# A change to a kernel

A Trainium2 kernel in raw Bass. Each change is traced through the code before it is run; then its result is given, and at the end why.

## The inputs

The reference program's inputs, by name, type and shape:

~~~text
x: float32 [2048, 512]
adj: float32 [2048, 2048]
L0_gnn_adj_scaling_factor: float32 []
L0_gnn_weight: float32 [512, 512]
L0_gnn_wgt_alpha: float32 []
L0_gnn_act_alpha: float32 []
L0_gnn_act_alpha2: float32 []
L1_gnn_W1: float32 [512, 64]
L1_gnn_W2: float32 [64, 64]
L1_gnn_W3: float32 [512, 64]
L1_gnn_U1_0: float32 [512, 512]
L1_gnn_U1_1: float32 [512, 512]
L1_gnn_U2_0: float32 [512, 512]
L1_gnn_U2_1: float32 [512, 512]
L1_gnn_gamma: float32 [512]
L1_gnn_beta: float32 [512]
~~~

## The kernel

This version passes the check below. Parts that the changes do not touch are left out, as marked.

~~~python
import numpy as np
import concourse.bass as bass
from concourse import mybir
from contextlib import ExitStack
F32, F16, I32 = mybir.dt.float32, mybir.dt.float16, mybir.dt.int32
ALU, ACT, AX = mybir.AluOpType, mybir.ActivationFunctionType, mybir.AxisListType
P = 128
N, D, DA = 2048, 512, 64
T = N // P
KC = D // P
G = 4
NG = T // G
CH = 512
NC = N // CH
ROUND = 12582912.0
EPS = 1e-5
SX, SW, SA, SV = 2.0 ** 10, 2.0 ** 8, 2.0 ** 10, 2.0 ** 8
LOG_SE = 13 * float(np.log(2.0))
# ... lines 19 to 23 left out
BISECT = 42
NEVER = 0
# ... lines 26 to 31 stand in the diff
    def __call__(self, ins, behind=0):
        self.n += 1
        ins.then_inc(self.sem, 1)
        self.eng.wait_ge(self.sem, self.base + self.n - behind)
    def free(self, ins):
        self.n += 1
        ins.then_inc(self.sem, 1)
def build(nc, x, adjT, scal, w, W1T, W2, W3, U10, U11, U20, U21, gamma, beta, out):
    ctx = ExitStack()
    with ctx:
        def sb(name, shape, dt):
            return ctx.enter_context(nc.sbuf_tensor(name, shape, dt))
        def bank(name):
            return ctx.enter_context(nc.psum_tensor(name, [P, CH], F32))
        def sem(name):
            return ctx.enter_context(nc.semaphore(name))
        def dram(name, shape, dt):
            return nc.dram_tensor(name, shape, dt, kind="Internal").ap()
        adj_parts = dram("adj_parts", [T, P, 2, N], F16)
        x_parts = dram("x_parts", [T, P, 2, D], F16)
        v_parts = dram("v_parts", [T, P, 2, D], F16)
        xu10_d = dram("xu10_d", [T, P, D], F32)
        z0_d = dram("z0_d", [T, P, D], F32)
        z1_d = dram("z1_d", [T, P, D], F32)
        x1_d = dram("x1_d", [T, P, D], F32)
        u21_d = dram("u21_d", [P, KC, 2, D], F16)
        XR = sb("XR", [P, T, 2, D], F16)
        VR = sb("VR", [P, T, 2, D], F16)
        x_all = XR[:, :, :, :].rearrange("p t h d -> p t (h d)").bitcast(F32)
        E = sb("E", [P, 2 * G, N], F32)
        Phh = sb("Phh", [P, N], F16)
        Plz = sb("Plz", [P, N], F16)
        Khl = sb("Khl", [P, 2, N], F16)
        EC = sb("EC", [P, 2, 2, CH], F16)
        ET = sb("ET", [P, 2, T, P], F16)
        AT = sb("AT", [P, 2, T, P], F16)
# ... lines 68 to 70 left out
        gam = sb("gam", [P, D], F32)
        bet = sb("bet", [P, D], F32)
        XF = sb("XF", [P, D], F32)
# ... lines 74 to 76 left out
        UO = sb("UO", [P, D], F32)
        RT = sb("RT", [P, D], F32)
        VHL = sb("VHL", [P, 2, D], F16)
        AD = sb("AD", [P, D], F32)
        ident = sb("ident", [P, P], F16)
        id_sa = sb("id_sa", [P, P], F16)
# ... lines 83 to 85 left out
        sc = sb("sc", [P, 32], F32)
        mv = sb("mv", [P, T, 2], F32)
# ... lines 88 to 94 stand in the diff
        lq = sb("lq", [P, 2 * G, NC], F32)
        tot = sb("tot", [P, 2 * G], F32)
        nmx = sb("nmx", [P, 2 * G], F32)
        g4 = sb("g4", [P, 32, G], F32)
        gi2 = sb("gi2", [P, 4, G], I32)
        WSQ = sb("WSQ", [P, D], mybir.dt.bfloat16)
        u0 = sb("u0", [P, G], F32)
        w8 = sb("w8", [P, G, 8], F32)
        pre = sb("pre", [P, G, 9], F32)
# ... lines 104 to 112 stand in the diff
        raw = E[:, 4:6, :]
        misc = E[:, 6, :].rearrange("p (a d) -> p a d", a=4)
# ... lines 115 to 125 left out
        TB = [bank("TB0"), bank("TB1")]
        AB, RB, XB, UB = bank("AB"), bank("RB"), bank("XB"), bank("UB")
# ... lines 128 to 133 left out
        s_raw, s_ah, s_al, s_mm2, s_atout, s_x1, s_x1out, s_var, s_pow = [sem(n) for n in (
            "s_raw", "s_ah", "s_al", "s_mm2", "s_atout", "s_x1", "s_x1out", "s_var", "s_pow")]
        s_xf, s_xh, s_xl, s_xout, s_xT, s_xTc, s_u, s_ue, s_uout, s_v, s_ve, s_vh, s_vl, s_vout, \
            s_pk, s_pkc, s_pklo = [sem(n) for n in (
                "s_xf", "s_xh", "s_xl", "s_xout", "s_xT", "s_xTc", "s_u", "s_ue", "s_uout",
                "s_v", "s_ve", "s_vh", "s_vl", "s_vout", "s_pk", "s_pkc", "s_pklo")]
        s_lf, s_lfree, s_lc, s_max, s_exp, s_gvar, s_gsig, s_lnu, s_u0, s_unres, s_any, s_kept = [
            sem(n) for n in ("s_lf", "s_lfree", "s_lc", "s_max", "s_exp", "s_gvar", "s_gsig", "s_lnu",
                             "s_u0", "s_unres", "s_any", "s_kept")]
        s_eh, s_el, s_ecfree, s_tf, s_tfree, s_et, s_a = [sem(n) for n in (
# ... lines 144 to 168 stand in the diff
            sp.dma_start(sc[:, 0:4], scal.partition_broadcast(P)).then_inc(s_scal, 16)
            sp.dma_start(x_all, x.rearrange("(t p) d -> p t d", p=P)).then_inc(s_xin, 16)
# ... lines 171 to 174 left out
            sp.dma_start(gam[:, :], gamma.partition_broadcast(P)).then_inc(s_gb, 16)
            sp.dma_start(bet[:, :], beta.partition_broadcast(P)).then_inc(s_gb, 16)
# ... lines 177 to 186 left out
            def x_store(n, t):
                sp.wait_ge(s_xl, n + 1 + OPEN)
                sp.dma_start(x_parts[t], XHL[:, :, :]).then_inc(s_xout, 16)
# ... lines 190 to 213 left out
            post0_stores(T - 2)
            l0_stores(T - 1)
# ... lines 216 to 259 stand in the diff
                sp.wait_ge(s_uout, 16 * T * (s + 1) + OPEN)
                sp.wait_ge(s_atout, 16 * T)
                sp.wait_ge(s_x1out, 16 * T + OPEN)
                sp.wait_ge(s_u21out, 16)
# ... lines 264 to 278 stand in the diff
            for x_ in opened:
                pool.sem_inc(x_, OPEN)
            q.memset(ident[:, :], 0.0).then_inc(s_ident, 1)
            q.memset(id_sa[:, :], 0.0).then_inc(s_ident, 1)
# ... lines 283 to 287 left out
            q.memset(mean_w[:, :], 1.0 / P).then_inc(s_const, 1)
# ... lines 289 to 296 stand in the diff
            q.tensor_tensor(sc[:, 11:12], sc[:, 10:11], powc[:, 0, 0:1], ALU.pow).then_inc(s_wscale, 1)
            pool.wait_ge(s_lnvar, 1)
            q.tensor_tensor(rstd[:, :], rstd[:, :], powc[:, 0, :], ALU.pow).then_inc(s_lnpow, 1)
            for n in range(4):
                pool.wait_ge(s_upart_h, n + 1)
                q.tensor_tensor(u_parts[n][:, :, 1, :], u_raw, u_parts[n][:, :, 0, :],
                                ALU.subtract).then_inc(s_upart_l, 1)
            def x_lo(n):
# ... lines 305 to 314 stand in the diff
                pool.wait_ge(s_pklo, 2 * n + 2 + OPEN)
            def v_lo(m):
                pool.wait_ge(s_vh, m + 1)
                q.tensor_tensor(VHL[:, 1, :], RT[:, :], VHL[:, 0, :], ALU.subtract).then_inc(s_vl, 1)
            def l0(t):
                pool.wait_ge(s_var, t + 1)
                q.tensor_tensor(sc[:, 14:15], sc[:, 13:14], powc[:, 0, 0:1], ALU.pow).then_inc(s_pow, 1)
            l0(0)
            x_lo(0)
# ... lines 324 to 394 stand in the diff
            pe.wait_ge(s_ident, 6)
            pe.wait_ge(s_const, 5)
            pe.wait_ge(s_vmean, 1)
            mm(LB[0][:, 0:2], mean_w[:, :], sc[:, 5:7], start=True, stop=True).then_inc(s_wstat, 1)
# ... lines 399 to 467 left out
            def logits(s, g):
                pe.wait_ge(s_pklo, 2 * T * (s + 1) + OPEN)
                with pe.Fori(g * G, g * G + G) as t:
                    for c in range(NC):
                        if s + g == 0:
                            pe.wait_ge(s_x1, T)
                        m = NC * (t + s * T) + c
                        if s or g:
                            pe.wait_ge(s_lc, m - 1 + OPEN)
                        elif c >= 2:
                            pe.wait_ge(s_lc, NC * t + c - 1 + OPEN)
                        else:
                            pe.wait_ge(s_lc, NC * t + OPEN)
# ... lines 481 to 534 stand in the diff
                        mm(UB[:, :], id_sw[:, :], XR[:, t, 0, :], start=True, stop=False)
                        mm(UB[:, :], id_sw[:, :], XR[:, t, 1, :], start=False, stop=False)
                    i = three(UB[:, :], xh, xl, lambda k: UW[:, k, 0, :], lambda k: UW[:, k, 1, :], first=(s == 1))
# ... lines 538 to 545 stand in the diff
            for n in range(4):
                act.wait_ge(s_uin, 16 * (n + 1))
                a(u_raw, u_raw, ACT.Copy, scale=SW).then_inc(s_uscaled, 1)
                act.wait_ge(s_uscaled, n + 1)
                a(u_parts[n][:, :, 0, :], u_raw, ACT.Copy).then_inc(s_upart_h, 1)
                with act.Fori(n * T // 4, (n + 1) * T // 4) as t:
                    act.wait_ge(s_xqT, t + 1 + OPEN)
                    act.wait_ge(s_mm1, t + OPEN)
                    a(XT[:, 0, :, :].rearrange("p k c -> p (k c)"), xb16[:, 0:D], ACT.Copy).then_inc(s_xqTc, 1)
# ... lines 555 to 567 left out
            def pk(n, s, t):
                act.wait_ge(s_pk, n + 1)
                act.wait_ge(s_pklo, 2 * n + OPEN)
                a(PKf[:, :], XB[:, 0:2 * P], ACT.Copy, scale=SV / (SX * SW)).then_inc(c_act, 1)
                a(Phh[:, bass.ts(t, P)], XB[:, 0:P], ACT.Copy, scale=SV / (SX * SW)).then_inc(c_act, 1)
                a(Khl[:, s, bass.ts(t, P)], XB[:, P:2 * P], ACT.Copy, scale=SV / (SX * SW)).then_inc(s_pkc, 1)
            def v_hi(m, stored):
                act.wait_ge(s_vout, 16 * stored + OPEN)
                a(VHL[:, 0, :], RT[:, :], ACT.Copy).then_inc(s_vh, 1)
# ... lines 577 to 601 left out
            def logits(s, g):
                gq = s * NG + g
                if gq == 1:
                    act.wait_ge(s_x1out, 16 * T + OPEN)
                for t in range(G):
                    qq, slot = gq * G + t, (gq % 2) * G + t
                    if gq >= 2:
                        act.wait_ge(s_el, NC * (qq - 2 * G + 1))
                    for c in range(NC):
                        act.wait_ge(s_lf, NC * qq + c + 1)
                        a(E[:, slot, c * CH:(c + 1) * CH], LB[c % 2][:, :], ACT.Copy, scale=1.0 / (SV * SV),
                          accum_out=ls[:, slot, c:c + 1]).then_inc(c_act, 1)
                        act.wait_ge(s_lc, NC * qq + c + OPEN)
                        a(WSQ[:, :], LB[c % 2][:, :], ACT.Square, scale=1.0 / (SV * SV),
                          accum_out=lq[:, slot, c:c + 1]).then_inc(s_lc, 1)
                for t in range(G):
                    qq, slot = gq * G + t, (gq % 2) * G + t
                    act.wait_ge(s_max, qq + 1)
                    a(E[:, slot, :], E[:, slot, :], ACT.Exp, bias=nmx[:, slot:slot + 1],
                      accum_out=tot[:, slot:slot + 1]).then_inc(s_exp, 1)
# ... lines 622 to 692 stand in the diff
            ch = Chain(dve, c_dve)
# ... lines 694 to 786 left out
            def row(k):
                return g4[:, k, :]
            def pair(k):
                return g4[:, k:k + 2, :]
# ... lines 791 to 819 left out
            def rank_equals(e, t):
# ... lines 821 to 841 left out
                v.scalar_tensor_tensor(cnt[k], e, thr, cnt[k], ALU.is_equal, ALU.mult)
# ... lines 843 to 851 stand in the diff
                ct(v.tensor_scalar(pair(MEAN), pair(MEAN), 1.0 / N, None, ALU.mult))
                ct(v.tensor_tensor(row(A1), row(MEAN), row(MEAN), ALU.mult))
                ct(v.tensor_tensor(row(VAR), row(MSQ), row(A1), ALU.subtract))
# ... lines 855 to 862 stand in the diff
                ct(v.tensor_tensor(row(A1), row(MEAN), row(VAR), ALU.add))
# ... lines 864 to 869 stand in the diff
                dve.wait_ge(s_u0, gq + 1)
                ct(v.tensor_copy(row(U), u0[:, :]))
                for it in range(SEARCH_N):
                    for slot, t in tiles:
                        if it == 0:
                            dve.wait_ge(s_exp, G * gq + t + 1)
# ... lines 876 to 882 stand in the diff
                                                   row(TGT), ALU.mult, ALU.add))
                    ct.free(v.copy_predicated(pair(HI), gi2[:, 0:2, :], pair(U)))
# ... lines 885 to 897 left out
                    elif it < SEARCH_N - 1:
# ... lines 899 to 901 left out
                        ct(v.tensor_tensor(row(A1), row(A1), row(A2), ALU.mult))
                        ct(v.tensor_scalar(row(A1), row(A1), 0.02, 0.98, ALU.max, ALU.min))
# ... lines 904 to 909 stand in the diff
                    ct.free(v.tensor_copy(pre[:, t, 0:1], g4[:, FHI, t:t + 1]))
# ... lines 911 to 921 left out
                v.tensor_reduce(flag[:, 0, 0:1], flag[:, 0, 5:9], AX.X, ALU.max).then_inc(s_unres, 1)
                dve.wait_ge(s_const, 1)
                dve.wait_ge(s_any, gq + 1)
                with dve.If(dve.value_load(flag[0:1, 1, 0:1].bitcast(I32)) != NEVER):
                    for slot, t in tiles:
                        with dve.If(dve.value_load(flag[0:1, 1, 1 + t:2 + t].bitcast(I32)) != NEVER):
                            bisect(E[:, slot, :], t)
                        with dve.If(dve.value_load(flag[0:1, 1, 5 + t:6 + t].bitcast(I32)) != NEVER):
                            rank_equals(E[:, slot, :], t)
                for slot, t in tiles:
# ... lines 932 to 948 stand in the diff
           L1_gnn_beta):
# ... lines 950 to 966 left out
~~~

## The check

Each version is built for the chip and then run in the instruction-level simulator with its race detector on. The run must end, and the outputs must be finite and agree with the reference within bounds. A version can fail by a data race, a semaphore race, a deadlock, NaN or inf, wrong values, a read of memory that it has not written, or a refusal by the build. The simulator fills memory that was never written with NaN and refuses most reads of bytes that still belong to an earlier tile. The race detector takes semaphore waits and drains, with what follows from them, as order. Queue order serves between TensorE's matmuls and transposes, except in the row-tile case below; on another engine it does not order a compute instruction's write after an earlier compute instruction's read, whatever the distance. It also counts as data races, when nothing orders them, two engines on one PSUM bank and 32-partition quadrant, reads included; two matmuls from different row tiles of one tiling mode into one bank and quadrant; and two Pool instructions in which different Q7 cores both read or both write the same 16 partitions, the cores being counted from each operand's start partition. A wait on an engine's compute instruction covers its earlier compute instructions. Most reads of SBUF or PSUM bytes last written under another tensor's name are refused, padding included.

## Change 1, to the kernel above

~~~diff
--- before.py
+++ after.py
@@ -26,6 +26,9 @@
 SLACK = 3.0
 OPEN = 1
 R_FIRST = 8
+R_HI = 2 + 2 * T
+R_ALL = R_HI + T
+R_CUTS = (0, 4, 18, 25, 29, 43, R_ALL)
 class Chain:
     def __init__(self, eng, sem, base=0):
         self.eng, self.sem, self.base, self.n = eng, sem, base, 0
@@ -88,7 +91,6 @@
         st6 = sb("st6", [P, 4, 6], F32)
         rstd = sb("rstd", [P, T], F32)
         powc = sb("powc", [P, 2, T], F32)
-        cst = sb("cst", [P, 3], F32)
         rinv = sb("rinv", [P, T], F32)
         rden = sb("rden", [P, 2 * G], F32)
         ls = sb("ls", [P, 2 * G, NC], F32)
@@ -104,9 +106,10 @@
         ge = sb("ge", [P, G, 9], F32)
         h8 = sb("h8", [P, G, 8], F32)
         flag = sb("flag", [P, 2, 9], F32)
-        fst = sb("fst", [P, 8], F32)
+        frs = sb("frs", [P, T], F32)
         ZT = Khl[:, 0, 0:2 * D].bitcast(F32)
-        XO = Khl[:, 0, 2 * D:4 * D].bitcast(F32)
+        fin_y = [E[:, 2 * h, :].rearrange("p (t d) -> p t d", t=G) for h in range(2)]
+        fin_x = [E[:, 2 * h + 1, :].rearrange("p (t d) -> p t d", t=G) for h in range(2)]
         sup = E[:, 0:2, :].rearrange("p a n -> p (a n)").bitcast(F16).rearrange("p (t d) -> p t d", t=T)
         U10p = E[:, 2, :].bitcast(F16).rearrange("p (k h d) -> p k h d", k=KC, h=2)
         U11p = E[:, 3, :].bitcast(F16).rearrange("p (k h d) -> p k h d", k=KC, h=2)
@@ -144,25 +147,25 @@
             "s_eh", "s_el", "s_ecfree", "s_tf", "s_tfree", "s_et", "s_a")]
         s_atinh, s_atinl, s_rh, s_adin, s_r, s_re, s_rsum, s_rout, s_xr, s_vr, s_u21in = [sem(n) for n in (
             "s_atinh", "s_atinl", "s_rh", "s_adin", "s_r", "s_re", "s_rsum", "s_rout", "s_xr", "s_vr", "s_u21in")]
-        s_fin, s_y, s_fsum, s_fmean, s_fsq, s_frs, s_fn, s_res, s_out = [sem(n) for n in (
-            "s_fin", "s_y", "s_fsum", "s_fmean", "s_fsq", "s_frs", "s_fn", "s_res", "s_out")]
+        s_zin, s_y, s_yout, s_fvar, s_frs, s_res, s_out = [sem(n) for n in (
+            "s_zin", "s_y", "s_yout", "s_fvar", "s_frs", "s_res", "s_out")]
+        s_finx, s_finy = ([sem(f"{n}{h}") for h in range(2)] for n in ("s_finx", "s_finy"))
         c_dve, c_act, c_pool = sem("c_dve"), sem("c_act"), sem("c_pool")
-        opened = [s_a, s_et, s_lc, s_mm1, s_out, s_pkc, s_pklo, s_re, s_res, s_rout, s_sup,
+        opened = [s_a, s_et, s_lc, s_mm1, s_y, s_yout, s_pkc, s_pklo, s_re, s_rout, s_sup,
                   s_tf, s_ue, s_uout, s_ve, s_vl, s_vout, s_x1out, s_xl, s_xqT, s_xqTc]
         block = ctx.enter_context(nc.Block())
         def weights_src(u):
             return u.rearrange("(k p) d -> p k d", p=P)
-        def step_order(s, logits, r_tiles, a_tiles):
+        def step_order(s, logits, r_tiles, pairs):
             logits(s, 0)
-            r_tiles(s, 0, R_FIRST)
+            r_tiles(s)
             for g in range(NG):
                 if g + 1 < NG:
                     logits(s, g + 1)
-                if g == NG - 1:
-                    r_tiles(s, T - 2, 2)
-                a_tiles(s, g)
-                if g < NG - 1:
-                    r_tiles(s, R_FIRST + 2 * g, 2)
+                pairs(s, g)
+        def in_pairs(eng, g, body):
+            with eng.Fori(0, G // 2) as p:
+                body(p * 2 + g * G, p + R_FIRST + g * (G // 2))
         @block.sync
         def _(sp):
             sp.dma_start(w_raw, weights_src(w)).then_inc(s_win, 16)
@@ -216,44 +219,89 @@
             post0_stores(T - 1)
             def logits(s, g):
                 pass
-            def r_tiles(s, t0, k):
-                def at_in(t):
-                    sp.wait_ge(s_rh, t + s * T)
-                    sp.dma_start(AT[:, 0, :, :].rearrange("p t c -> p (t c)"), adj_parts[t, :, 0]).then_inc(s_atinh, 16)
-                    sp.wait_ge(s_r, t + s * T)
-                    sp.dma_start(AT[:, 1, :, :].rearrange("p t c -> p (t c)"), adj_parts[t, :, 1]).then_inc(s_atinl, 16)
-                def ad_in(t):
-                    sp.wait_ge(s_rsum, t + s * T)
-                    sp.dma_start(AD[:, :], (z0_d if s else xu10_d)[t]).then_inc(s_adin, 16)
-                def store(t):
-                    if s == 0:
-                        sp.wait_ge(s_vl, t + T + 1 + OPEN)
-                        sp.dma_start(v_parts[t], VHL[:, :, :]).then_inc(s_vout, 16)
-                    else:
-                        sp.wait_ge(s_rsum, t + T + 1)
-                        sp.dma_start(z1_d[t], RT[:, :]).then_inc(s_rout, 16)
-                at_in(t0)
-                ad_in(t0)
-                with sp.Fori(t0 + 1, t0 + k) as t:
-                    at_in(t)
-                    ad_in(t)
-                    store(t - 1)
-                store(t0 + k - 1)
-            def a_tiles(s, g):
+            def at_hi_in(s, t):
+                sp.wait_ge(s_rh, t + s * T)
+                sp.dma_start(AT[:, 0, :, :].rearrange("p t c -> p (t c)"), adj_parts[t, :, 0]).then_inc(s_atinh, 16)
+            def at_lo_in(s, t):
+                sp.wait_ge(s_r, t + s * T)
+                sp.dma_start(AT[:, 1, :, :].rearrange("p t c -> p (t c)"), adj_parts[t, :, 1]).then_inc(s_atinl, 16)
+            def ad_in(s, t):
+                sp.wait_ge(s_rsum, t + s * T)
+                sp.dma_start(AD[:, :], (z0_d if s else xu10_d)[t]).then_inc(s_adin, 16)
+            def r_store(s, t):
+                if s == 0:
+                    sp.wait_ge(s_vl, t + T + 1 + OPEN)
+                    sp.dma_start(v_parts[t], VHL[:, :, :]).then_inc(s_vout, 16)
+                else:
+                    sp.wait_ge(s_rsum, t + T + 1)
+                    sp.dma_start(z1_d[t], RT[:, :]).then_inc(s_rout, 16)
+            def r_tiles(s):
+                at_hi_in(s, 0)
+                at_lo_in(s, 0)
+                ad_in(s, 0)
+                with sp.Fori(1, R_FIRST + 1) as t:
+                    at_hi_in(s, t)
+                    at_lo_in(s, t)
+                    ad_in(s, t)
+                    r_store(s, t - 1)
+            def z_in(t):
+                sp.wait_ge(s_y, t + OPEN)
+                sp.wait_ge(s_rout, 16 * t + 16 + OPEN)
+                sp.dma_start(ZT, z1_d[t]).then_inc(s_zin, 16)
+            def y_store(t):
+                sp.wait_ge(s_y, t + 1 + OPEN)
+                sp.dma_start(z1_d[t], UO[:, :]).then_inc(s_yout, 16)
+            def z0_store(t):
+                sp.wait_ge(s_ue, t + T + 1 + OPEN)
+                sp.dma_start(z0_d[t], UO[:, :]).then_inc(s_uout, 16)
+            def fin_in(b, y=True, x=True):
+                if b >= 2:
+                    sp.wait_ge(s_out, 16 * (b - 1))
+                rows = slice(G * b, G * b + G)
+                if x:
+                    sp.dma_start(fin_x[b % 2], x1_d[rows].rearrange("t p d -> p t d")).then_inc(s_finx[b % 2], 16)
+                if y:
+                    sp.wait_ge(s_yout, 16 * G * (b + 1) + OPEN)
+                    sp.dma_start(fin_y[b % 2], z1_d[rows].rearrange("t p d -> p t d")).then_inc(s_finy[b % 2], 16)
+            def fin_out(b):
+                sp.wait_ge(s_res, b + 1)
+                sp.dma_start(out[G * b:G * b + G].rearrange("t p d -> p t d"), fin_y[b % 2]).then_inc(s_out, 16)
+            def pair(s, t, r, last):
+                if s == 0:
+                    x_store(t + T, t)
+                    z0_store(t)
+                    if not last:
+                        at_hi_in(s, r + 1)
+                    x_store(t + T + 1, t + 1)
+                else:
+                    z_in(t)
+                    y_store(t)
+                    if not last:
+                        at_hi_in(s, r + 1)
+                if not last:
+                    at_lo_in(s, r + 1)
+                    ad_in(s, r + 1)
+                r_store(s, r)
+                if s == 0:
+                    z0_store(t + 1)
+                else:
+                    z_in(t + 1)
+                    y_store(t + 1)
+            def pairs(s, g):
+                if g < NG - 1:
+                    in_pairs(sp, g, lambda t, r: pair(s, t, r, False))
+                    return
                 if s:
-                    sp.wait_ge(s_rout, 16 * (R_FIRST + 2 * g if g < NG - 1 else T) + OPEN)
-                with sp.Fori(g * G, g * G + G) as t:
-                    n = t + (s + 1) * T
-                    if s == 0:
-                        x_store(n, t)
-                        sp.wait_ge(s_ue, n + 1 + OPEN)
-                        sp.dma_start(z0_d[t], UO[:, :]).then_inc(s_uout, 16)
-                    else:
-                        sp.wait_ge(s_res, t + OPEN)
-                        sp.dma_start(ZT, z1_d[t]).then_inc(s_fin, 16)
-                        sp.dma_start(XO, x1_d[t]).then_inc(s_fin, 16)
-                        sp.wait_ge(s_res, t + 1 + OPEN)
-                        sp.dma_start(out[t], UO[:, :]).then_inc(s_out, 16)
+                    sp.wait_ge(s_el, NC * (T + G * (NG - 1)))
+                    fin_in(0)
+                    fin_in(1)
+                pair(s, T - 4, T - 2, False)
+                if s:
+                    fin_out(0)
+                    fin_in(2)
+                    fin_out(1)
+                    fin_in(3, y=False)
+                pair(s, T - 2, T - 1, True)
             for s in range(2):
                 sp.wait_ge(s_vout, 16 * T * (s + 1) + OPEN)
                 sp.wait_ge(s_xout, 16 * T * (s + 1))
@@ -264,15 +312,19 @@
                 if s:
                     sp.wait_ge(s_u, 2 * T)
                     sp.wait_ge(s_r, T)
+                    sp.wait_ge(s_rsum, T)
                 sp.dma_start(VR[:, :, :, :].rearrange("p t h d -> p t (h d)"),
                              v_parts.rearrange("t p h d -> p t (h d)")).then_inc(s_vr, 16)
                 sp.dma_start(XR[:, :, :, :].rearrange("p t h d -> p t (h d)"),
                              x_parts.rearrange("t p h d -> p t (h d)")).then_inc(s_xr, 16)
                 if s:
                     sp.dma_start(UW[:, :, :, :], u21_d).then_inc(s_u21in, 16)
-                step_order(s, logits, r_tiles, a_tiles)
+                step_order(s, logits, r_tiles, pairs)
+            fin_out(2)
+            fin_in(3, x=False)
+            fin_out(3)
             sp.wait_ge(s_rout, 16 * T + OPEN)
-            sp.wait_ge(s_out, 16 * T + OPEN)
+            sp.wait_ge(s_out, 16 * NG)
         @block.gpsimd
         def _(pool):
             q = nc.gpsimd
@@ -289,8 +341,6 @@
             q.memset(ones16[:, :], 1.0).then_inc(s_const, 1)
             q.memset(powc[:, 0, :], -0.5).then_inc(s_const, 1)
             q.memset(powc[:, 1, :], 0.5).then_inc(s_const, 1)
-            for k, val in enumerate((-1.0 / D, 1.0 / D, EPS * SV * SV)):
-                q.memset(cst[:, k:k + 1], val)
             q.memset(Plz[:, :], 0.0).then_inc(s_const, 1)
             pool.wait_ge(s_const, 4)
             pool.wait_ge(s_wvar, 1)
@@ -305,10 +355,10 @@
                 pool.wait_ge(s_xf, n + 1)
                 pool.wait_ge(s_xh, n + 1)
                 q.tensor_tensor(XHL[:, 1, :], XF[:, :], XHL[:, 0, :], ALU.subtract).then_inc(s_xl, 1)
-            def pk_lo(n, s, t):
+            def pk_lo(n, s, t, before, count):
                 i = bass.ts(t, P)
                 pool.wait_ge(s_pkc, n + 1 + OPEN)
-                pool.wait_ge(s_vl if s == 0 else s_xl, n + 1 + OPEN)
+                pool.wait_ge(before, count + OPEN)
                 q.tensor_tensor(Plz[0:DA, i], PKf[0:DA, 0:P], Phh[0:DA, i], ALU.subtract).then_inc(s_pklo, 1)
                 pool.wait_ge(s_pklo, 2 * n + 1 + OPEN)
                 q.tensor_tensor(Khl[DA:P, s, i], PKf[DA:P, P:2 * P], Khl[DA:P, s, i], ALU.subtract).then_inc(s_pklo, 1)
@@ -324,71 +374,60 @@
             with pool.Fori(1, T) as t:
                 l0(t)
                 v_lo(t - 1)
-                pk_lo(t - 1, 0, t - 1)
+                pk_lo(t - 1, 0, t - 1, s_vl, t)
                 x_lo(t)
             v_lo(T - 1)
-            pk_lo(T - 1, 0, T - 1)
+            pk_lo(T - 1, 0, T - 1, s_vl, T)
             def any_row(gq):
                 pool.wait_ge(s_unres, gq + 1)
                 q.partition_all_reduce(flag[:, 1, :], flag[:, 0, :], P, bass.bass_isa.ReduceOp.max).then_inc(s_any, 1)
             def logits(s, g):
-                if g:
-                    any_row(s * NG + g - 1)
                 pool.wait_ge(s_gvar, s * NG + g + 1)
                 q.tensor_tensor(g4[:, 3, :], g4[:, 2, :], powc[:, 1, 0:G], ALU.pow).then_inc(s_gsig, 1)
-            def r_tiles(s, t0, k):
-                with pool.Fori(t0, t0 + k) as t:
-                    r = t + s * T
-                    pool.wait_ge(s_adin, 16 * r + 16)
-                    pool.wait_ge(s_re, r + 1 + OPEN)
-                    q.tensor_tensor(RT[:, :], RT[:, :], AD[:, :], ALU.add).then_inc(s_rsum, 1)
+            def r_sum(s, t):
+                r = t + s * T
+                pool.wait_ge(s_adin, 16 * r + 16)
+                pool.wait_ge(s_re, r + 1 + OPEN)
+                q.tensor_tensor(RT[:, :], RT[:, :], AD[:, :], ALU.add).then_inc(s_rsum, 1)
+                if s == 0:
+                    v_lo(T + r)
+            def r_tiles(s):
+                with pool.Fori(0, R_FIRST) as t:
+                    r_sum(s, t)
+            def pair(s, t, r, last_group):
+                def e_lo(h, c):
+                    qq = t + h + s * T
+                    pool.wait_ge(s_eh, NC * qq + c + 1)
+                    q.tensor_tensor(EC[:, c % 2, 1, :], E[:, (t + h) % (2 * G), c * CH:(c + 1) * CH],
+                                    EC[:, c % 2, 0, :], ALU.subtract).then_inc(s_el, 1)
+                e_lo(0, 0)
+                e_lo(0, 1)
+                for h in range(2):
+                    n = t + h + (s + 1) * T
+                    e_lo(h, 2)
+                    e_lo(h, 3)
+                    if h == 0:
+                        e_lo(1, 0)
+                        e_lo(1, 1)
+                    x_lo(n)
+                    if h == 1:
+                        r_sum(s, r)
                     if s == 0:
-                        v_lo(T + r)
-            def a_tiles(s, g):
-                with pool.Fori(g * G, g * G + G) as t:
-                    qq = t + s * T
-                    slot = t % (2 * G)
-                    pool.wait_ge(s_kept, qq + 1)
-                    for c in range(NC):
-                        pool.wait_ge(s_eh, NC * qq + c + 1)
-                        i = q.tensor_tensor(EC[:, c % 2, 1, :], E[:, slot, c * CH:(c + 1) * CH],
-                                            EC[:, c % 2, 0, :], ALU.subtract)
-                        i.then_inc(s_el, 1)
-                    x_lo(qq + T)
-                    if s == 0:
-                        pk_lo(qq + T, 1, t)
+                        pk_lo(n, 1, t + h, s_vl if h else s_xl, r + T + 1 if h else n + 1)
                     else:
-                        pool.wait_ge(s_fin, 32 * t + 32)
-                        pool.wait_ge(s_ue, qq + T + 1 + OPEN)
+                        pool.wait_ge(s_zin, 16 * (t + h) + 16)
+                        pool.wait_ge(s_ue, n + 1 + OPEN)
                         q.tensor_tensor(UO[:, :], UO[:, :], ZT, ALU.add).then_inc(s_y, 1)
-                        pool.wait_ge(s_fsum, t + 1)
-                        q.tensor_tensor(fst[:, 1:2], fst[:, 0:1], cst[:, 0:1], ALU.mult).then_inc(s_fmean, 1)
-                        pool.wait_ge(s_fsq, t + 1)
-                        q.tensor_tensor(fst[:, 3:4], fst[:, 2:3], cst[:, 1:2], ALU.mult).then_inc(c_pool, 1)
-                        pool.wait_ge(c_pool, 4 * t + 1)
-                        q.tensor_tensor(fst[:, 3:4], fst[:, 3:4], cst[:, 2:3], ALU.add).then_inc(c_pool, 1)
-                        pool.wait_ge(c_pool, 4 * t + 2)
-                        q.tensor_tensor(fst[:, 4:5], fst[:, 3:4], powc[:, 0, 0:1], ALU.pow).then_inc(c_pool, 1)
-                        pool.wait_ge(c_pool, 4 * t + 3)
-                        q.tensor_tensor(fst[:, 5:6], fst[:, 4:5], fst[:, 1:2], ALU.mult).then_inc(s_frs, 1)
-                        q.tensor_tensor(XO, XO, bet[:, :], ALU.add).then_inc(c_pool, 1)
-                        pool.wait_ge(c_pool, 4 * t + 4)
-                        pool.wait_ge(s_fn, 2 * t + 1)
-                        q.tensor_tensor(UO[:, :], UO[:, :], gam[:, :], ALU.mult).then_inc(s_fn, 1)
-                        pool.wait_ge(s_fn, 2 * t + 2)
-                        q.tensor_tensor(UO[:, :], UO[:, :], XO, ALU.add).then_inc(s_res, 1)
-            for s in range(2):
-                logits(s, 0)
-                r_tiles(s, 0, R_FIRST)
-                for g in range(NG):
-                    if g + 1 < NG:
-                        logits(s, g + 1)
-                    else:
-                        any_row(s * NG + g)
-                        r_tiles(s, T - 2, 2)
-                    a_tiles(s, g)
-                    if g < NG - 1:
-                        r_tiles(s, R_FIRST + 2 * g, 2)
+                        if last_group:
+                            b = t + h - (T - G)
+                            pool.wait_ge(s_fvar, b + 1)
+                            i = bass.ts(b, G)
+                            q.tensor_tensor(frs[:, i], frs[:, i], powc[:, 0, 0:G], ALU.pow).then_inc(s_frs, 1)
+            def pairs(s, g):
+                any_row(s * NG + g)
+                in_pairs(pool, g, lambda t, r: pair(s, t, r, g == NG - 1))
+            step_order(0, logits, r_tiles, pairs)
+            step_order(1, logits, r_tiles, pairs)
         @block.tensor
         def _(pe):
             mm, tr = nc.tensor.matmul, nc.tensor.transpose
@@ -481,54 +520,69 @@
                         keys = Khl[:, s, c * CH:(c + 1) * CH]
                         mm(LB[c % 2][:, :], Phh[:, bass.ts(t, P)], keys, start=True, stop=False)
                         mm(LB[c % 2][:, :], Plz[:, bass.ts(t, P)], keys, start=False, stop=True).then_inc(s_lf, 1)
-            def r_tiles(s, t0, k):
+            def r_products(s, t, a, b):
+                r = t + s * T
+                for k in range(a, b):
+                    if k == 0:
+                        pe.wait_ge(s_atinh, 16 * r + 16)
+                        pe.wait_ge(s_re, r + OPEN)
+                    if k == R_HI:
+                        pe.wait_ge(s_atinl, 16 * r + 16)
+                    j = (k - 2) // 2 if k < R_HI else k - R_HI
+                    if k < 2:
+                        i = mm(RB[:, :], id_sa[:, :], VR[:, t, k, :], start=(k == 0), stop=False)
+                    elif k < R_HI:
+                        i = mm(RB[:, :], AT[:, 0, j, :], VR[:, j, k % 2, :], start=False, stop=False)
+                    else:
+                        i = mm(RB[:, :], AT[:, 1, j, :], VR[:, j, 0, :], start=False, stop=(k == R_ALL - 1))
+                    if k == R_HI - 1:
+                        i.then_inc(s_rh, 1)
+                    if k == R_ALL - 1:
+                        i.then_inc(s_r, 1)
+            def r_tiles(s):
                 pe.wait_ge(s_vr, 16 * (s + 1))
-                with pe.Fori(t0, t0 + k) as t:
-                    r = t + s * T
-                    pe.wait_ge(s_atinh, 16 * r + 16)
-                    pe.wait_ge(s_re, r + OPEN)
-                    mm(RB[:, :], id_sa[:, :], VR[:, t, 0, :], start=True, stop=False)
-                    mm(RB[:, :], id_sa[:, :], VR[:, t, 1, :], start=False, stop=False)
-                    for j in range(T):
-                        for b in range(2):
-                            i = mm(RB[:, :], AT[:, 0, j, :], VR[:, j, b, :], start=False, stop=False)
-                    i.then_inc(s_rh, 1)
-                    pe.wait_ge(s_atinl, 16 * r + 16)
-                    for j in range(T):
-                        i = mm(RB[:, :], AT[:, 1, j, :], VR[:, j, 0, :], start=False, stop=(j == T - 1))
-                    i.then_inc(s_r, 1)
-            def a_tiles(s, g):
-                pe.wait_ge(s_xr, 16 * (s + 1))
-                if s:
-                    pe.wait_ge(s_u21in, 16)
-                with pe.Fori(g * G, g * G + G) as t:
+                with pe.Fori(0, R_FIRST) as t:
+                    r_products(s, t, 0, R_ALL)
+            def terms_transposed(s, g, qq, c):
+                m = NC * qq + c
+                pe.wait_ge(s_eh, m + 1)
+                if s or g or c >= 2:
+                    pe.wait_ge(s_et, m - 1 + OPEN)
+                else:
+                    pe.wait_ge(s_et, NC * qq + OPEN)
+                pe.wait_ge(s_el, m + 1)
+                for h in range(2):
+                    for b in range(CH // P):
+                        i = tr(TB[c % 2][:, :].bitcast(F16)[:, (h * NC + b) * P:(h * NC + b + 1) * P],
+                               EC[:, c % 2, h, b * P:(b + 1) * P], ident[:, :])
+                i.then_inc(s_tf, 1)
+            def terms_product(qq):
+                pe.wait_ge(s_xf, qq + T)
+                for c in range(NC):
+                    pe.wait_ge(s_et, NC * qq + c + 1 + OPEN)
+                    for b in range(CH // P):
+                        j = c * (CH // P) + b
+                        for x_, y_ in ((0, 0), (0, 1), (1, 0)):
+                            i = mm(AB[:, :], ET[:, x_, j, :], XR[:, j, y_, :], start=(j == 0 and x_ == y_ == 0),
+                                   stop=(j == T - 1 and x_ == 1))
+                i.then_inc(s_a, 1)
+            def pair(s, g, t0, r):
+                cuts = iter(zip(R_CUTS, R_CUTS[1:]))
+                for h in range(2):
+                    t = t0 + h
                     qq = t + s * T
                     n = qq + T
-                    for c in range(NC):
-                        m = NC * qq + c
-                        pe.wait_ge(s_eh, m + 1)
-                        if s or g or c >= 2:
-                            pe.wait_ge(s_et, m - 1 + OPEN)
-                        else:
-                            pe.wait_ge(s_et, NC * qq + OPEN)
-                        pe.wait_ge(s_el, m + 1)
-                        for h in range(2):
-                            for b in range(CH // P):
-                                i = tr(TB[c % 2][:, :].bitcast(F16)[:, (h * NC + b) * P:(h * NC + b + 1) * P],
-                                       EC[:, c % 2, h, b * P:(b + 1) * P], ident[:, :])
-                        i.then_inc(s_tf, 1)
-                    pe.wait_ge(s_xf, n)
-                    for c in range(NC):
-                        pe.wait_ge(s_et, NC * qq + c + 1 + OPEN)
-                        for b in range(CH // P):
-                            j = c * (CH // P) + b
-                            for x_, y_ in ((0, 0), (0, 1), (1, 0)):
-                                i = mm(AB[:, :], ET[:, x_, j, :], XR[:, j, y_, :], start=(j == 0 and x_ == y_ == 0),
-                                       stop=(j == T - 1 and x_ == 1))
-                    i.then_inc(s_a, 1)
+                    terms_transposed(s, g, qq, 0)
+                    terms_transposed(s, g, qq, 1)
+                    r_products(s, r, *next(cuts))
+                    terms_transposed(s, g, qq, 2)
+                    terms_transposed(s, g, qq, 3)
+                    terms_product(qq)
+                    r_products(s, r, *next(cuts))
                     if s == 0:
                         pe.wait_ge(s_pkc, n + OPEN)
                     x_transposed(n)
+                    r_products(s, r, *next(cuts))
                     pe.wait_ge(s_xTc, n + 1)
                     pe.wait_ge(s_ue, n + OPEN)
                     if s == 0:
@@ -538,8 +592,13 @@
                     i.then_inc(s_u, 1)
                     if s == 0:
                         pk_product(n)
-            step_order(0, logits, r_tiles, a_tiles)
-            step_order(1, logits, r_tiles, a_tiles)
+            def pairs(s, g):
+                pe.wait_ge(s_xr, 16 * (s + 1))
+                if s:
+                    pe.wait_ge(s_u21in, 16)
+                in_pairs(pe, g, lambda t, r: pair(s, g, t, r))
+            step_order(0, logits, r_tiles, pairs)
+            step_order(1, logits, r_tiles, pairs)
         @block.scalar
         def _(act):
             a = nc.scalar.activation
@@ -622,71 +681,76 @@
                     if t == 1:
                         act.wait_ge(s_lnu, gq + 1)
                         a(u0[:, :], g4[:, 10, :], ACT.Exp).then_inc(s_u0, 1)
-            def r_tiles(s, t0, k):
-                with act.Fori(t0, t0 + k) as t:
-                    r = t + s * T
-                    act.wait_ge(s_r, r + 1)
-                    if s == 0:
-                        act.wait_ge(s_vl, r + T + OPEN)
+            def r_out(s, t):
+                r = t + s * T
+                act.wait_ge(s_r, r + 1)
+                if s == 0:
+                    act.wait_ge(s_vl, r + T + OPEN)
+                else:
+                    act.wait_ge(s_vl, 2 * T + OPEN)
+                    act.wait_ge(s_rout, 16 * t + OPEN)
+                a(RT[:, :], RB[:, :], ACT.Copy, scale=rinv[:, bass.ds(t, 1)]).then_inc(s_re, 1)
+                if s == 0:
+                    act.wait_ge(s_rsum, r + 1)
+                    v_hi(r + T, r + T)
+            def r_tiles(s):
+                with act.Fori(0, R_FIRST) as t:
+                    r_out(s, t)
+            def pair(s, g, t, r):
+                def split(h, c):
+                    qq = t + h + s * T
+                    act.wait_ge(s_kept, qq + 1)
+                    if s or g or h or c >= 2:
+                        act.wait_ge(s_tf, NC * qq + c - 1 + OPEN)
                     else:
-                        act.wait_ge(s_vl, 2 * T + OPEN)
-                        act.wait_ge(s_rout, 16 * t + OPEN)
-                    a(RT[:, :], RB[:, :], ACT.Copy, scale=rinv[:, bass.ds(t, 1)]).then_inc(s_re, 1)
-                    if s == 0:
-                        act.wait_ge(s_rsum, r + 1)
-                        v_hi(r + T, r + T)
-            def a_tiles(s, g):
-                with act.Fori(g * G, g * G + G) as t:
-                    qq = t + s * T
+                        act.wait_ge(s_tf, NC * qq + OPEN)
+                    a(EC[:, c % 2, 0, :], E[:, (t + h) % (2 * G), c * CH:(c + 1) * CH], ACT.Copy).then_inc(s_eh, 1)
+                def collect(h, c):
+                    qq = t + h + s * T
+                    act.wait_ge(s_tf, NC * qq + c + 1 + OPEN)
+                    act.wait_ge(s_a, qq + OPEN)
+                    b = CH // P
+                    a(ET[:, :, c * b:(c + 1) * b, :],
+                      TB[c % 2][:, :].bitcast(F16).rearrange("p (h b c) -> p h b c", h=2, b=b),
+                      ACT.Copy).then_inc(s_et, 1)
+                split(0, 0)
+                split(0, 1)
+                for h in range(2):
+                    qq = t + h + s * T
                     n = qq + T
-                    slot = t % (2 * G)
-                    act.wait_ge(s_kept, qq + 1)
-                    def split(c):
-                        m = NC * qq + c
-                        if s or g or c >= 2:
-                            act.wait_ge(s_tf, m - 1 + OPEN)
-                        else:
-                            act.wait_ge(s_tf, NC * qq + OPEN)
-                        a(EC[:, c % 2, 0, :], E[:, slot, c * CH:(c + 1) * CH], ACT.Copy).then_inc(s_eh, 1)
-                    def collect(c):
-                        m = NC * qq + c
-                        act.wait_ge(s_tf, m + 1 + OPEN)
-                        act.wait_ge(s_a, qq + OPEN)
-                        b = CH // P
-                        a(ET[:, :, c * b:(c + 1) * b, :],
-                          TB[c % 2][:, :].bitcast(F16).rearrange("p (h b c) -> p h b c", h=2, b=b),
-                          ACT.Copy).then_inc(s_et, 1)
-                    split(0)
-                    split(1)
-                    for c in range(NC):
-                        collect(c)
-                        if c + 2 < NC:
-                            split(c + 2)
+                    collect(h, 0)
+                    split(h, 2)
+                    collect(h, 1)
+                    split(h, 3)
+                    collect(h, 2)
+                    collect(h, 3)
+                    if h == 0:
+                        split(1, 0)
+                        split(1, 1)
                     act.wait_ge(s_a, qq + 1 + OPEN)
                     act.wait_ge(s_xl, n + OPEN)
                     act.wait_ge(s_kept, qq + 1)
-                    a(XF[:, :], AB[:, :], ACT.Copy, scale=rden[:, bass.ds(slot, 1)]).then_inc(s_xf, 1)
+                    a(XF[:, :], AB[:, :], ACT.Copy, scale=rden[:, bass.ds((t + h) % (2 * G), 1)]).then_inc(s_xf, 1)
                     act.wait_ge(s_xf, n + 1)
                     act.wait_ge(s_xT, n)
                     act.wait_ge(s_xout, 16 * (n if s == 0 else 2 * T))
                     a(XHL[:, 0, :], XF[:, :], ACT.Copy).then_inc(s_xh, 1)
                     x_transposed(n)
+                    if h == 1:
+                        r_out(s, r)
                     act.wait_ge(s_u, n + 1)
                     if s == 0:
                         act.wait_ge(s_uout, 16 * n + OPEN)
-                        a(UO[:, :], UB[:, :], ACT.Copy, scale=SV / (SX * SW)).then_inc(s_ue, 1)
-                        pk(n, 1, t)
                     else:
-                        act.wait_ge(s_out, 16 * t + OPEN)
-                        a(UO[:, :], UB[:, :], ACT.Copy, scale=SV / (SX * SW)).then_inc(s_ue, 1)
-                        act.wait_ge(s_y, t + 1)
-                        a(WSQ[:, :], UO[:, :], ACT.Copy, accum_out=fst[:, 0:1]).then_inc(s_fsum, 1)
-                        act.wait_ge(s_fmean, t + 1)
-                        a(WSQ[:, :], UO[:, :], ACT.Square, bias=fst[:, 1:2], accum_out=fst[:, 2:3]).then_inc(s_fsq, 1)
-                        act.wait_ge(s_frs, t + 1)
-                        a(UO[:, :], UO[:, :], ACT.Identity, scale=fst[:, 4:5], bias=fst[:, 5:6]).then_inc(s_fn, 1)
-            step_order(0, logits, r_tiles, a_tiles)
-            step_order(1, logits, r_tiles, a_tiles)
+                        act.wait_ge(s_uout, 32 * T + OPEN)
+                        act.wait_ge(s_yout, 16 * (t + h) + OPEN)
+                    a(UO[:, :], UB[:, :], ACT.Copy, scale=SV / (SX * SW)).then_inc(s_ue, 1)
+                    if s == 0:
+                        pk(n, 1, t + h)
+            def pairs(s, g):
+                in_pairs(act, g, lambda t, r: pair(s, g, t, r))
+            step_order(0, logits, r_tiles, pairs)
+            step_order(1, logits, r_tiles, pairs)
         @block.vector
         def _(dve):
             v = nc.vector
@@ -843,9 +907,11 @@
                 v.drain()
                 v.scalar_tensor_tensor(e, cnt[k], 1.0, e, ALU.is_lt, ALU.mult)
                 v.drain()
-            def group(gq, par, ct):
-                tiles = [(par * G + t, t) for t in range(G)]
-                sl = slice(par * G, par * G + G)
+            def slots_of(g):
+                first = (g % 2) * G
+                return [(first + t, t) for t in range(G)], bass.ds(first, G)
+            def first_guess(g, gq, ct):
+                tiles, sl = slots_of(g)
                 dve.wait_ge(s_lc, NC * G * gq + NC * G + OPEN)
                 ct.free(v.tensor_reduce(row(MEAN), ls[:, sl, :], AX.X, ALU.add))
                 ct(v.tensor_reduce(row(MSQ), lq[:, sl, :], AX.X, ALU.add))
@@ -855,8 +921,8 @@
                 ct(v.tensor_scalar(row(VAR), row(VAR), 1e-12, None, ALU.max))
                 v.tensor_copy(row(C0), row(VAR)).then_inc(s_gvar, 1)
                 for slot, t in tiles:
-                    ct(v.tensor_reduce(nmx[:, slot:slot + 1], E[:, slot, :], AX.X, ALU.max))
-                    v.tensor_scalar(nmx[:, slot:slot + 1], nmx[:, slot:slot + 1], -1.0, LOG_SE, ALU.mult,
+                    ct(v.tensor_reduce(row(A2)[:, t:t + 1], E[:, slot, :], AX.X, ALU.max))
+                    v.tensor_scalar(nmx[:, bass.ds(slot, 1)], row(A2)[:, t:t + 1], -1.0, LOG_SE, ALU.mult,
                                     ALU.add).then_inc(s_max, 1)
                 dve.wait_ge(s_gsig, gq + 1)
                 dve.wait_ge(s_max, G * gq + G)
@@ -864,6 +930,8 @@
                 ct(v.scalar_tensor_tensor(row(A1), row(SIG), -Z_P, row(A1), ALU.mult, ALU.add))
                 ct(v.tensor_tensor(row(A1), row(A1), nmx[:, sl], ALU.add))
                 v.tensor_scalar(row(LNU), row(A1), LOG_SE - 0.05, None, ALU.min).then_inc(s_lnu, 1)
+            def search(g, gq, ct):
+                tiles, sl = slots_of(g)
                 v.memset(row(LO), 0.0)
                 v.memset(row(HI), E_TOP)
                 ct.free(v.memset(row(FHI), 0.0))
@@ -876,7 +944,7 @@
                         ct(s_of(E[:, slot, :], t, U, ALU.is_gt), behind=(1 if t < G - 1 else 0))
                     if it == 0:
                         ct(v.tensor_scalar(row(TGT), tot[:, sl], TOP_P, None, ALU.mult))
-                        ct(v.tensor_copy(row(FLO), tot[:, sl]))
+                        ct(v.tensor_scalar(row(FLO), tot[:, sl], 1.0, None, ALU.mult))
                     ct(v.tensor_tensor(gi2[:, 0:2, :], both(F_), both(TGT), ALU.is_lt), behind=1)
                     ct(v.tensor_tensor(gi2[:, 2:4, :], both(F_), both(TGT), ALU.is_ge))
                     ct.free(v.scalar_tensor_tensor(row(A3), row(U), -SLACK if it >= SEARCH_N - 3 else 0.0,
@@ -904,6 +972,8 @@
                         ct(v.tensor_tensor(row(A2), row(HI), row(LO), ALU.subtract))
                         ct(v.tensor_tensor(row(A1), row(A1), row(A2), ALU.mult))
                         ct(v.tensor_tensor(row(U), row(LO), row(A1), ALU.add))
+            def settle(g, gq, ct):
+                tiles, sl = slots_of(g)
                 for slot, t in tiles:
                     ct(v.scalar_tensor_tensor(WS[:, :], E[:, slot, :], g4[:, HI, t:t + 1], E[:, slot, :],
                                               ALU.is_le, ALU.mult))
@@ -932,17 +1002,51 @@
                     i = v.scalar_tensor_tensor(E[:, slot, :], E[:, slot, :], g4[:, THR, t:t + 1], E[:, slot, :],
                                                ALU.is_ge, ALU.mult, accum_out=g4[:, DEN, t:t + 1])
                     ct(i)
-                    v.reciprocal(rden[:, slot:slot + 1], g4[:, DEN, t:t + 1]).then_inc(s_kept, 1)
+                    ct(v.reciprocal(row(A1)[:, t:t + 1], g4[:, DEN, t:t + 1]))
+                    v.tensor_scalar(rden[:, bass.ds(slot, 1)], row(A1)[:, t:t + 1], 1.0, None,
+                                    ALU.mult).then_inc(s_kept, 1)
             start = base
             for s in range(2):
                 SEARCH_N = SEARCH[s]
-                PER = 2 * (44 + 17 * SEARCH_N)
-                with dve.Fori(0, NG // 2) as pr:
-                    ct = Chain(dve, c_dve, pr * PER + start)
-                    for par in range(2):
-                        group(2 * pr + par + s * NG, par, ct)
-                    assert ct.n == PER, (ct.n, PER)
-                start += PER * (NG // 2)
+                GUESS_C, GROUP_C = 13, 35 + 17 * SEARCH_N
+                ct = Chain(dve, c_dve, start)
+                first_guess(0, s * NG, ct)
+                assert ct.n == GUESS_C
+                start += GUESS_C
+                with dve.Fori(0, NG - 1) as g:
+                    ct = Chain(dve, c_dve, g * (GROUP_C + GUESS_C) + start)
+                    search(g, g + s * NG, ct)
+                    first_guess(g + 1, g + (s * NG + 1), ct)
+                    settle(g, g + s * NG, ct)
+                    assert ct.n == GROUP_C + GUESS_C, (ct.n, GROUP_C)
+                start += (NG - 1) * (GROUP_C + GUESS_C)
+                ct = Chain(dve, c_dve, start)
+                search(NG - 1, s * NG + NG - 1, ct)
+                settle(NG - 1, s * NG + NG - 1, ct)
+                start += GROUP_C
+            ch = Chain(dve, c_dve, start)
+            dve.wait_ge(s_gb, 32)
+            def wide(u):
+                return u[:, :].unsqueeze(1).broadcast_to([P, G, D])
+            for b in range(NG):
+                y, x1 = fin_y[b % 2], fin_x[b % 2]
+                dve.wait_ge(s_finx[b % 2], 16 * (b // 2) + 16)
+                ch.free(v.tensor_tensor(x1, x1, wide(bet), ALU.add))
+                dve.wait_ge(s_finy[b % 2], 16 * (b // 2) + 16)
+                for t in range(G):
+                    ch(v.bn_stats(st6[:, t, :], y[:, t, :]))
+                for t in range(G):
+                    ch(v.bn_aggr(mv[:, G * b + t, :], st6[:, t, :]))
+                v.tensor_scalar(frs[:, G * b:G * b + G], mv[:, G * b:G * b + G, 1], EPS * SV * SV, None,
+                                ALU.add).then_inc(s_fvar, 1)
+                dve.wait_ge(s_frs, b + 1)
+                for t in range(G):
+                    m = G * b + t
+                    ch.free(v.tensor_scalar(y[:, t, :], y[:, t, :], mv[:, m, 0:1], frs[:, m:m + 1],
+                                            ALU.subtract, ALU.mult))
+                dve.wait_ge(c_dve, ch.base + ch.n)
+                ch(v.tensor_tensor(y, y, wide(gam), ALU.mult))
+                v.tensor_tensor(y, y, x1, ALU.add).then_inc(s_res, 1)
 _INS = ["x", "adjT", "scal", "w", "W1T", "W2", "W3", "U10", "U11", "U20", "U21", "gamma", "beta"]
 def kernel(x, adj, L0_gnn_adj_scaling_factor, L0_gnn_weight, L0_gnn_wgt_alpha, L0_gnn_act_alpha, L0_gnn_act_alpha2,
            L1_gnn_W1, L1_gnn_W2, L1_gnn_W3, L1_gnn_U1_0, L1_gnn_U1_1, L1_gnn_U2_0, L1_gnn_U2_1, L1_gnn_gamma,
~~~

### Trace

1. Hunks, in order.
   - Constants R_HI=34, R_ALL=50 and R_CUTS; `cst` and `fst` go, `frs` comes.
   - `fin_y`, `fin_x` view E slots 0 to 3; XO goes.
   - Semaphores: s_zin, s_yout, s_fvar, s_finx0/1, s_finy0/1 come; s_y and s_yout become opened; s_out and s_res stop being opened.
   - `step_order`, `in_pairs`: two A tiles and one R tile per trip.
   - SP: helpers `pair`, `fin_in`, `fin_out`.
   - Pool: `pk_lo` takes its wait as arguments; any_row moves; `pair`.
   - PE: R products cut into six pieces. ACT: split, collect and r_out interleaved.
   - DVE: `group` becomes first_guess, search and settle with register slots, then a final layer norm.

2. Indices. `body(p * 2 + g * G, p + R_FIRST + g * (G // 2))`: g=0 gives (0,8),(2,9); g=1 gives (4,10),(6,11); g=3 gives (12,14),(14,15). R tiles 0 to 7 come from `r_tiles`, so all 16 are covered once. SP's last group writes (12,14),(14,15) by hand, which agrees.

3. R pieces. The cuts are 0-4, 4-18, 18-25 for h=0 and 25-29, 29-43, 43-50 for h=1: six `next(cuts)`. k=0,1 take id_sa, k=2..33 give j=0..15 with b=k%2, and k=34..49 the low part. s_rh comes at k=33, s_r at k=49. Does another group break RB's accumulation? The pieces between them write TB, AB, XB, UB, which are other banks, and `first_mm` clears only its own bank as the Trainium skill's PSUM page states. k=0 waits s_re >= r+OPEN, so ACT has read RB.

4. Loads for R. `at_hi_in(s, r + 1)` waits s_rh >= r+1+sT, `at_lo_in` s_r, `ad_in` s_rsum at the same count. Trip (0,8), s=0: tile 8 was loaded in r_tiles' last trip (t=8), tile 9 is loaded in this pair. Trip (14,15) is `last` and loads nothing. AT and AD are overwritten only after their reader.

5. Could a pair deadlock, s=0? ACT h=1: x_transposed, then r_out waits s_r; PE issues piece 43-50 straight after its x_transposed and before waiting for s_xTc. Pool: x_lo, r_sum (waits s_re), v_lo (waits s_vh); ACT's v_hi waits s_rsum, which r_sum gives. Pool issues e_lo(1,0), e_lo(1,1) before x_lo of h=0; ACT issues split(1,0), split(1,1) before XF. split(1,1) needs s_tf for all four chunks of h=0, and PE's need s_el of h=0, issued earlier. SP waits s_xl, s_ue, s_rh, s_xl, s_r, s_rsum, s_vl, s_ue in an order that matches. No cycle.

6. Pair, s=1, t=0, r=8. z_in(0) waits s_y >= 1 (open) and s_rout >= 17; stores 0 to 7 are issued. Can a later store's increments meet this? r_out of tile t waits s_rout >= 16t+OPEN before rewriting RT, so store t is issued only after store t-1 landed: no mixing. t=12, r=14: z_in(12) needs 13 stores, 14 exist; z_in(13) follows r_store(14); z_in(15) needs 16 and follows r_store(15). UO is rewritten after s_yout >= 16(t+h)+1, so y stores are serial too. The first UO write waits s_uout >= 32T+1, the 2T stores.

7. z1_d[t]: read by z_in, rewritten by y_store after s_y t+1, which Pool gave after s_zin 16t+16. ZT lies in Khl[:, 0], while step 1's keys are Khl[:, 1]. Ordered.

8. pk_lo. h=0: s_xl >= n+1+OPEN names x_lo(n), the Pool instruction before it. h=1: s_vl >= r+T+1+OPEN names v_lo(T+r). The second half, starting at partition 64, waits for the first, and the kept line waits s_pklo 2n+2 before the next. The core rule is served.

9. The wait on s_kept left Pool. Does e_lo race DVE's in-place write of E? It waits s_eh, whose ACT split waited s_kept >= qq+1.

10. DVE order: search(g), first_guess(g+1), settle(g). Pool: logits(g+1) waits s_gvar, then any_row(g). first_guess gives gvar before settle gives s_unres, so the orders agree. ACT logits(g+1) precedes pairs(g) and needs s_max(g+1), s_lnu(g+1), both from first_guess. search(g) needs only s_exp(g), s_u0(g). ACT writes u0 for g+1 after s_lnu(g+1), after DVE copied U.

11. Counts. first_guess: 2 reductions, pair, A1, VAR, max, 4 maxima, 3 A1 lines = 13 = GUESS_C. Formerly 44+17N per group; 4 chained reciprocals add 4, so 48+17N = 13+35+17N. Bases step by that figure.

12. Does first_guess(g+1) spoil what settle(g) needs? By name it writes MEAN, MSQ, A1, A2, VAR, C0, LNU and, through Pool, SIG; the printed part of settle reads HI, THR, DEN. Row numbers and part of settle are left out, so an alias cannot be judged. Write after read: the last unchained instruction, LNU reading A1, is followed by chained waits before settle's reciprocal writes A1; search's memsets of LO and HI follow settle's chained reciprocal.

13. nmx, tot, rden and ls alternate by group parity. rden of group g+2 is written after s_exp(g+2), which covers ACT's earlier reads. A register slot replaces a literal one only through `bass.ds` or an index, as elsewhere.

14. fin buffers: 4×512 = 2048 words = one E slot. fin_in(0) waits s_el >= 4(16+12) = 112: groups up to 2, the last user of slots 0 to 3, are done through eh and kept. Group 3 uses slots 4 to 7. The tensor name stays E.

15. Final order. Pool tile 12 waits s_fvar 1: DVE has finished settle(3), whose any_row preceded Pool's pairs, and finy0 needs y stores 0 to 3. Tile 13 waits s_fvar 2; fin_in(1) was issued. Then fin_out(0), fin_in(2) (s_out 16, s_yout 193), fin_out(1), x of batch 3 (s_out 32). Tile 14 waits s_fvar 3: present. Tile 15 gives s_y before waiting s_fvar 4, so y_store(15) runs, fin_in(3, x=False) sees s_yout 257, and DVE goes on. No cycle.

16. Each finx and finy has its own semaphore, batches 2 and 3 waiting 32. s_out reaches 64 at the end. Opened lists match: waits with OPEN on s_y, s_yout; none on s_res, s_out, s_zin.

17. Final arithmetic: x1+beta; bn_stats over 512, aggregate, variance + EPS·SV², Pool power -0.5, (y-mean)·rstd, times gamma, plus x1. This is the old formula. `dve.wait_ge(c_dve, ch.base + ch.n)` covers the four free writes before gamma, and s_gb 32 covers gam and bet. frs is written by DVE before Pool reads it.

18. Forecast: no fault is found. The riskiest access is the DMA into E slots 0 to 3 while group 3 is still running, closed by `sp.wait_ge(s_el, NC * (T + G * (NG - 1)))`. Remaining doubt lies in the unprinted g4 rows and in the builder's handling of register slots. A pass is expected.

Verdict before the run: it passes the check (chance of passing: 77 in 100).

### Result

The version passed the check.

## Why change 1 passed

A near version failed with a semaphore race:

~~~text
SemaphoreRace: DVE (I-12770) waits for semaphore $185 s_finx >= 16, which can be met by SP (I-717) (incremented it to 16) and also by SP (I-720) (incremented it to 32): on hardware the wait may pass after either.
~~~

From that version to this one (the hunks that bear on the fault; 2 others are left out):

~~~diff
--- before.py
+++ after.py
@@ -148,6 +148,7 @@
         s_atinh, s_atinl, s_rh, s_adin, s_r, s_re, s_rsum, s_rout, s_xr, s_vr, s_u21in = [sem(n) for n in (
             "s_atinh", "s_atinl", "s_rh", "s_adin", "s_r", "s_re", "s_rsum", "s_rout", "s_xr", "s_vr", "s_u21in")]
-        s_zin, s_y, s_yout, s_finx, s_finy, s_fvar, s_frs, s_res, s_out = [sem(n) for n in (
-            "s_zin", "s_y", "s_yout", "s_finx", "s_finy", "s_fvar", "s_frs", "s_res", "s_out")]
+        s_zin, s_y, s_yout, s_fvar, s_frs, s_res, s_out = [sem(n) for n in (
+            "s_zin", "s_y", "s_yout", "s_fvar", "s_frs", "s_res", "s_out")]
+        s_finx, s_finy = ([sem(f"{n}{h}") for h in range(2)] for n in ("s_finx", "s_finy"))
         c_dve, c_act, c_pool = sem("c_dve"), sem("c_act"), sem("c_pool")
         opened = [s_a, s_et, s_lc, s_mm1, s_y, s_yout, s_pkc, s_pklo, s_re, s_rout, s_sup,
@@ -259,8 +260,8 @@
                 rows = slice(G * b, G * b + G)
                 if x:
-                    sp.dma_start(fin_x[b % 2], x1_d[rows].rearrange("t p d -> p t d")).then_inc(s_finx, 16)
+                    sp.dma_start(fin_x[b % 2], x1_d[rows].rearrange("t p d -> p t d")).then_inc(s_finx[b % 2], 16)
                 if y:
                     sp.wait_ge(s_yout, 16 * G * (b + 1) + OPEN)
-                    sp.dma_start(fin_y[b % 2], z1_d[rows].rearrange("t p d -> p t d")).then_inc(s_finy, 16)
+                    sp.dma_start(fin_y[b % 2], z1_d[rows].rearrange("t p d -> p t d")).then_inc(s_finy[b % 2], 16)
             def fin_out(b):
                 sp.wait_ge(s_res, b + 1)
@@ -1028,7 +1031,7 @@
             for b in range(NG):
                 y, x1 = fin_y[b % 2], fin_x[b % 2]
-                dve.wait_ge(s_finx, 16 * b + 16)
+                dve.wait_ge(s_finx[b % 2], 16 * (b // 2) + 16)
                 ch.free(v.tensor_tensor(x1, x1, wide(bet), ALU.add))
-                dve.wait_ge(s_finy, 16 * b + 16)
+                dve.wait_ge(s_finy[b % 2], 16 * (b // 2) + 16)
                 for t in range(G):
                     ch(v.bn_stats(st6[:, t, :], y[:, t, :]))
~~~

The easiest place to break was the pair of prefetches, `fin_in(0)` and `fin_in(1)`. SP issues both x loads with no wait on the first load's landing or on its consumer; the `s_yout` and `s_el` waits between and before them say nothing of it.

In the near version both loads raised one `s_finx`. The message has SP I-717 raise it to 16 and I-720 to 32, the first two of its increments and so those two loads, while DVE I-12770 waits for 16. The rule comes from the message, and the Trainium skill's DMA page supports it: two DMAs in flight on one semaphore can fill each other's count, so a slot needs its own. No run of the near version on a chip is shown.

Here `.then_inc(s_finx[b % 2], 16)` and `.then_inc(s_finy[b % 2], 16)` give each half its own semaphore, and DVE waits `16 * (b // 2) + 16`: 16, 16, 32, 32. Batch b and batch b+2 still share one. `sp.wait_ge(s_out, 16 * (b - 1))` orders them: batch 2 loads after `s_out` 16, which needs `s_res` 1, which DVE gives only after its waits for 16 on half 0. Batch 3 needs `s_out` 32, so `s_res` 2, in the same way.

The trace in hindsight. The forecast was right. Steps 15 and 16 together hold the deciding facts: `s_out` 16 and 32 before the reloads, and "Each finx and finy has its own semaphore, batches 2 and 3 waiting 32". Neither asks whether the 16 and the 32 could mix, so the race is closed by facts set down rather than by a test. Step 18 names another access, the load into E slots 0 to 3; its count 4(16+12) = 112 is right.

Step 12's list of what the printed part of settle reads leaves out FHI, read by `ct.free(v.tensor_copy(pre[:, t, 0:1], g4[:, FHI, t:t + 1]))`; first_guess does not write that row by name, so the step's conclusion stands. Step 3's list of banks and step 5's order rest on the unprinted body of `x_transposed`, step 12 on unprinted row numbers. The result settles for the simulator step 12's alias doubt and step 18's doubt about register slots.

To carry over. When a change prefetches two DMA batches into alternating buffers, check that each in-flight buffer that is waited for on its own has its own completion semaphore, and that a reload's increment is ordered after the consumer's wait for the earlier one or after the increments which that wait counted.
